# A change to a kernel

A Trainium2 kernel in Tile for eight cores. Each change is traced through the code before it is run; then its result is given, and at the end why.

## The inputs

From the reference program:

~~~python
kernel_name = 'mk_sandwich_d1_jaxref_r8_b0f2b5'
~~~

The reference program's inputs, by name, type and shape, before any split over the cores:

~~~text
L0_attn_x: bfloat16 [8, 256, 256]
L0_attn_Wq: bfloat16 [256, 256]
L0_attn_Wk: bfloat16 [256, 64]
L0_attn_Wv: bfloat16 [256, 64]
L0_attn_Wo: bfloat16 [256, 256]
L0_attn_b_out: bfloat16 [256]
L0_ffn_w_router: bfloat16 [8, 256]
L0_ffn_wg: bfloat16 [8, 640, 256]
L0_ffn_wu: bfloat16 [8, 640, 256]
L0_ffn_wd: bfloat16 [8, 256, 640]
L0_ffn_sg: bfloat16 [2, 640, 256]
L0_ffn_su: bfloat16 [2, 640, 256]
L0_ffn_sd: bfloat16 [2, 256, 640]
~~~

## The kernel

This version passes the check below.

~~~python
import numpy as np
import concourse.bass as bass
from concourse import mybir
F32 = mybir.dt.float32
BF = mybir.dt.bfloat16
H16 = mybir.dt.float16
ACT = mybir.ActivationFunctionType
ALU = mybir.AluOpType
AX = mybir.AxisListType
T, D, NH, NG, HD = 256, 256, 32, 8, 8
E, I = 8, 640
PMAX = 60000.0
FALLBACK = True
SCALE = 1.0 / np.sqrt(8.0)
NEG = -1.0e30
def input_shard_spec():
    return {"L0_attn_x": (("core_a", "core_b", "hbm"), None, None)}
def _consts():
    h = np.zeros((128, 1664), np.float32)
    h[:, 0:128] = np.eye(128)
    inv = 1.0 / 10000.0 ** (np.arange(0, HD, 2, dtype=np.float32) / HD)
    fr = np.outer(np.arange(T, dtype=np.float32), inv)
    p = np.arange(128)
    h[:, 128:128 + T] = np.cos(fr).T[p % 4]
    h[:, 128 + T:128 + 2 * T] = np.sin(fr).T[p % 4] * np.where(p % 8 < 4, -1.0, 1.0)[:, None]
    for k in range(4):
        h[:, 640 + 128 * k:768 + 128 * k] = ((p % 32) // 8 == k)[:, None]
        h[:, 1152 + 128 * k:1280 + 128 * k] = (p // 32 == k)[:, None]
    sel = np.zeros((128, 4, 128), np.float32)
    for j in range(4):
        for g in range(4):
            for d in range(8):
                sel[32 * g + 8 * j + d, j, 32 * g + d] = 1.0
    f = np.zeros((128, 142), np.float32)
    f[:, 0:128] = np.eye(128)
    for k in range(4):
        f[:, 128 + k] = (p % 32) // 8 == k
    f[:, 132] = p % 32 != 8
    f[:, 133] = -1.0 * (p % 32 == 8)
    for k in range(4):
        f[:, 134 + k] = p // 32 == k
    for tb in range(2):
        f[:, 138 + tb] = 1.0 / ((p + 128 * tb) * 2.0 ** -7 + 2.0 ** -14)
    b = np.zeros((128, 256), np.float32)
    b[:, 0:128] = np.where(p[None, :] > p[:, None], NEG, 0.0)
    b[:, 128:] = np.eye(128)
    return h, sel.reshape(128, 512), f, b
def kernel(tc, ins, outs):
    nc = tc.nc
    x_d = ins["L0_attn_x"]
    h_np, sel_np, f_np, b_np = _consts()
    import ml_dtypes
    ch_d = nc.inline_tensor(h_np.astype(np.float16), name="ch16")
    cs_d = nc.inline_tensor(sel_np.astype(np.float16), name="csel")
    cf_d = nc.inline_tensor(f_np, name="cf32")
    cb_d = nc.inline_tensor(b_np.astype(ml_dtypes.bfloat16), name="cbf")
    SYNC = mybir.DependencyInfo(mybir.DependencyClass.Sync, mybir.DependencyReason.DATA)
    with tc.sbuf_pool(name="w", bufs=1) as wp, tc.sbuf_pool(name="wk", bufs=3) as wk, \
            tc.psum_pool(name="ps", bufs=3) as ps:
        BUFS = {"s2": 3, "ms": 1, "pv": 1}
        def P(shape, dt, tag):
            return ps.tile(shape, dt, tag=tag, name=tag, bufs=BUFS[tag])
        def S2():
            return P([128, 2, 512], F32, "s2")
        MANUAL = {mybir.EngineType.PE, mybir.EngineType.Activation, mybir.EngineType.DVE, mybir.EngineType.Pool}
        msched = tc.manual_schedule(engines=MANUAL)
        msched.__enter__()
        res = wp.tile([128, 2, D + 2], BF, name="res")
        wz = wp.tile([128, 512], H16, name="wz")
        nc.vector.memset(wz[:], 0.0)
        wbank = P([128, 512], F32, "pv")
        def warm(n):
            for _ in range(n):
                nc.tensor.matmul(wbank[:], lhsT=wz[:, 0:128], rhs=wz[:], start=True, stop=True, skip_group_check=True)
        x_sb = wp.tile([128, 2, D], BF, name="x_sb")
        wq = wp.tile([128, 2, 256], BF, name="wq")
        wkk = wp.tile([128, 2, 64], BF, name="wkk")
        wv = wp.tile([128, 2, 64], BF, name="wv")
        ch = wp.tile([128, 640], H16, name="ch")
        cm = wp.tile([128, 2, 4, 128], H16, name="cm")
        cf = wp.tile([128, f_np.shape[1]], F32, name="cf")
        cb = wp.tile([128, 256], BF, name="cb")
        cs = wp.tile([128, 4, 128], H16, name="cs")
        wo = wp.tile([128, 2, 256], BF, name="wo")
        bo = wp.tile([1, 256], BF, name="bo")
        wr = wp.tile([8, 256], BF, name="wr")
        nc.sync.dma_start(out=x_sb[:, 0, :], in_=x_d[0, 0:128])
        nc.scalar.dma_start(out=wkk[:], in_=ins["L0_attn_Wk"].rearrange("(k p) c -> p k c", p=128))
        nc.sync.dma_start(out=wq[:], in_=ins["L0_attn_Wq"].rearrange("(k p) c -> p k c", p=128))
        nc.scalar.dma_start(out=ch[:], in_=ch_d[:, 0:640])
        nc.sync.dma_start(out=x_sb[:, 1, :], in_=x_d[0, 128:256])
        nc.scalar.dma_start(out=cm[:].rearrange("p a j t -> p (a j t)"), in_=ch_d[:, 640:1664])
        nc.sync.dma_start(out=wv[:], in_=ins["L0_attn_Wv"].rearrange("(k p) c -> p k c", p=128))
        def late_loads():
            nc.gpsimd.dma_start(out=wo[:], in_=ins["L0_attn_Wo"].rearrange("(k p) c -> p k c", p=128))
            nc.gpsimd.dma_start(out=bo[:], in_=ins["L0_attn_b_out"].rearrange("(o c) -> o c", o=1))
            nc.gpsimd.dma_start(out=cf[:], in_=cf_d[:, :])
            nc.gpsimd.dma_start(out=cb[:], in_=cb_d[:, :])
            nc.gpsimd.dma_start(out=wr[:], in_=ins["L0_ffn_w_router"][:, :])
            nc.gpsimd.dma_start(out=cs[:].rearrange("p j m -> p (j m)"), in_=cs_d[:, :])
        identh = ch[:, 0:128]
        cosT = ch[:, 128:128 + T]
        sinT = ch[:, 128 + T:128 + 2 * T]
        ident32 = cf[:, 0:128]
        lo = cf[:, 138:140]
        maskb = cb[:, 0:128]
        identb = cb[:, 128:256]
        nc.scalar.preload_act_table(ACT.Exp)
        nhalf = wp.tile([128, 2], F32, name="nhalf")
        nc.gpsimd.memset(nhalf[:], -0.5)
        econ = wp.tile([128, 8], F32, name="econ")
        nc.gpsimd.memset(econ[:], float(np.exp(1.0)))
        va = wp.tile([128, 2, NG, 9], H16, name="va")
        nc.gpsimd.memset(va[:, :, :, 8:9], 1.0)
        ones = wp.tile([1, 128], BF, name="ones")
        nc.gpsimd.memset(ones[:], 1.0)
        onec = wp.tile([128, 1], BF, name="onec")
        nc.gpsimd.memset(res[:, 0, D:D + 2], 0.0)
        nc.gpsimd.memset(onec[:], 1.0)
        rank = wp.tile([128, 8], F32, name="rank")
        for e in range(8):
            nc.gpsimd.memset(rank[:, e:e + 1], float(8 - e))
        warm(9)
        tri = wp.tile([128, 512], H16, name="tri")
        nc.gpsimd.memset(tri[:], 1.0)
        nc.gpsimd.affine_select(out=tri[:], in_=tri[:], pattern=[[0, 4], [1, 128]], compare_op=ALU.is_ge,
                                fill=0.0, base=0, channel_multiplier=-1)
        def ln_stats(src, name):
            mv = wk.tile([128, 2], F32, name=name + "mv")
            ve = wk.tile([128, 1], F32, name=name + "ve")
            rs = wk.tile([128, 1], F32, name=name + "rs")
            st = wk.tile([128, 6], F32, name=name + "st")
            first = nc.vector.bn_stats(out=st[:], in_=src)
            nc.vector.bn_aggr(out=mv[:], in_=st[:])
            nc.vector.tensor_scalar_add(out=ve[:], in0=mv[:, 1:2], scalar1=1e-5)
            nc.gpsimd.tensor_tensor(out=rs[:], in0=ve[:], in1=nhalf[:, 0:1], op=ALU.pow)
            return mv, rs, first
        wqk = wp.tile([128, 2, 2, 2, 256], BF, name="wqk")
        xnT = wp.tile([128, 2, T], H16, name="xnT")
        v1 = wq[:].rearrange("p k (h d) -> p k h d", d=8)
        kv = wkk[:].rearrange("p k (g d) -> p k g d", d=8)
        v2 = wqk[:, :, 1, 0, :].rearrange("p k (h d) -> p k h d", d=8)
        def ln1_apply(b, mv, rs):
            xn = wk.tile([128, D], H16, name="xn")
            nc.vector.tensor_scalar(out=xn[:], in0=x_sb[:, b, :], scalar1=mv[:, 0:1], scalar2=rs[:],
                                    op0=ALU.subtract, op1=ALU.mult)
            return xn
        def ln1_transpose(b, xn):
            tp = P([128, 2, 128], H16, "ms")
            for k in range(2):
                nc.tensor.transpose(tp[:, k, :], xn[:, 128 * k:128 * k + 128], identh)
            nc.scalar.copy(out=xnT[:, :, 128 * b:128 * b + 128], in_=tp[:])
        mv0, rs0, gate = ln_stats(x_sb[:, 0, :], "l1")
        for k in range(2):
            wka = wqk[:, k, 0, 1, :].rearrange("p (g j d) -> p g j d", g=8, j=4)
            wkr = wqk[:, k, 1, 1, :].rearrange("p (g j d) -> p g j d", g=8, j=4)
            nc.vector.tensor_copy(out=wka, in_=kv[:, k].unsqueeze(2).broadcast_to([128, 8, 4, 8]))
            nc.gpsimd.tensor_copy(out=wkr[:, :, :, 0:4], in_=kv[:, k, :, 4:8].unsqueeze(2).broadcast_to([128, 8, 4, 4]))
            nc.gpsimd.tensor_copy(out=wkr[:, :, :, 4:8], in_=kv[:, k, :, 0:4].unsqueeze(2).broadcast_to([128, 8, 4, 4]))
        nc.scalar.copy(out=v2[:, :, :, 0:4], in_=v1[:, :, :, 4:8])
        nc.scalar.copy(out=v2[:, :, :, 4:8], in_=v1[:, :, :, 0:4])
        xn0 = ln1_apply(0, mv0, rs0)
        ln1_transpose(0, xn0)
        warm(2)
        mv1, rs1, _ = ln_stats(x_sb[:, 1, :], "l1")
        xn1 = ln1_apply(1, mv1, rs1)
        late_loads()
        def tload(shape, name, src):
            t_ = wp.tile(shape, BF, name=name)
            i_ = nc.sync.dma_start_transpose(out=t_[:], in_=src)
            tc.add_manual_dep(i_.ins, gate.ins.name, SYNC, reason="weights after the first loads")
            return t_
        ffw = []
        for nm, e2 in [("s", 0)] + [("w", e) for e in range(4)]:
            g = tload([128, 2, 2 * I], f"{nm}g{e2}", ins[f"L0_ffn_{nm}g"][2 * e2:2 * e2 + 2].rearrange("e i h -> (e i) h"))
            u = tload([128, 2, 2 * I], f"{nm}u{e2}", ins[f"L0_ffn_{nm}u"][2 * e2:2 * e2 + 2].rearrange("e i h -> (e i) h"))
            d = tload([128, 5, 2 * D], f"{nm}d{e2}", ins[f"L0_ffn_{nm}d"][2 * e2:2 * e2 + 2].rearrange("e h i -> (e h) i"))
            ffw += [(g, u, d, 0), (g, u, d, 1)]
        qk = wp.tile([128, 2, 2, T], H16, name="qk")
        qbd = wp.tile([128, 2, 4, T], H16, name="qbd")
        kg = wp.tile([128, 2, 4, T], H16, name="kg")
        def project_pe(b):
            tsl = slice(128 * b, 128 * b + 128)
            pr = S2()
            prv = pr[:].rearrange("p a (q c t) -> p a q c t", q=2, c=2)
            for ar in (1, 0):
                for q in range(2):
                    for c in range(2):
                        for k in range(2):
                            w_ = wq[:, k, 128 * c:128 * c + 128] if (ar, q) == (0, 0) else wqk[:, k, ar, q, 128 * c:128 * c + 128]
                            nc.tensor.matmul(prv[:, ar, q, c, :], lhsT=w_, rhs=xnT[:, k, tsl], start=(k == 0), stop=(k == 1))
            return pr
        def rotary(b, pr):
            tsl = slice(128 * b, 128 * b + 128)
            r16 = wk.tile([128, 4, 128], H16, name="r16")
            nc.scalar.copy(out=r16[:], in_=pr[:, 1, :].rearrange("p (a t) -> p a t", a=4))
            t1 = wk.tile([128, 4, 128], H16, name="t1")
            nc.vector.tensor_tensor(out=t1[:], in0=pr[:, 0, :].rearrange("p (a t) -> p a t", a=4),
                                    in1=cosT[:, tsl].unsqueeze(1).broadcast_to([128, 4, 128]), op=ALU.mult)
            t2 = wk.tile([128, 4, 128], H16, name="t2")
            nc.vector.tensor_tensor(out=t2[:], in0=r16[:], in1=sinT[:, tsl].unsqueeze(1).broadcast_to([128, 4, 128]), op=ALU.mult)
            nc.vector.tensor_tensor(out=qk[:, :, :, tsl].rearrange("p q c t -> p (q c) t"), in0=t1[:], in1=t2[:], op=ALU.add)
            for hf in range(2):
                nc.vector.tensor_tensor(out=kg[:, hf, :, tsl], in0=qk[:, 1, hf, tsl].unsqueeze(1).broadcast_to([128, 4, 128]),
                                        in1=cm[:, 1], op=ALU.mult)
                nc.vector.tensor_tensor(out=qbd[:, hf, :, tsl], in0=qk[:, 0, hf, tsl].unsqueeze(1).broadcast_to([128, 4, 128]),
                                        in1=cm[:, 0], op=ALU.mult)
        def project_v(b):
            tsl = slice(128 * b, 128 * b + 128)
            v = P([128, 64], F32, "ms")
            for k in range(2):
                nc.tensor.matmul(v[:], lhsT=xnT[:, k, tsl], rhs=wv[:, k, :], start=(k == 0), stop=(k == 1))
            nc.scalar.copy(out=va[:, b, :, 0:8], in_=v[:].rearrange("p (g d) -> p g d", d=8))
        pr0 = project_pe(0)
        rotary(0, pr0)
        ln1_transpose(1, xn1)
        pr1 = project_pe(1)
        rotary(1, pr1)
        project_v(0)
        project_v(1)
        ctxT = wp.tile([128, 2, T], H16, name="ctxT")
        x1 = wp.tile([128, 2, D], F32, name="x1")
        xfT = wp.tile([128, 2, T], F32, name="xfT")
        xbT = wp.tile([128, 2, T], BF, name="xbT")
        every = wp.tile([128, 2, 8, D + 2], BF, name="every")
        okt = wp.tile([128, 2, NH], BF, name="okt")
        comb = wp.tile([128, 2, 8], F32, name="comb")
        wrT = wp.tile([128, 2, 8], F32, name="wrT")
        acc = wp.tile([128, 2, D], F32, name="acc")
        jobs = [[(0, u // 4, u % 4, 0), (0, (u + 1) // 4, (u + 1) % 4, 0)] for u in range(0, 8, 2)]
        jobs += [[(1, u // 4, u % 4, 0), (1, u // 4, u % 4, 1)] for u in range(8)]
        pts, pvt = {}, {}
        def S(i):
            st = S2()
            for z, (tb, hf, gg, sb) in enumerate(jobs[i]):
                nc.tensor.matmul(st[:, z, :], lhsT=kg[:, hf, gg, 128 * sb:128 * sb + 128],
                                 rhs=qbd[:, hf, :, 128 * tb:128 * tb + 128], start=True, stop=True, skip_group_check=True)
            pt = wk.tile([128, 2, 512], H16, name="pt", bufs=6)
            nc.scalar.activation(out=pt[:], in_=st[:], func=ACT.Exp, scale=float(SCALE))
            z0 = 0 if tb == 0 else 1
            sel = pt[:, z0:2, :].rearrange("p z (j t) -> p (z j) t", j=4)
            if i in (1, 2, 3):
                sel = pt[:, 1, :].rearrange("p (j t) -> p j t", j=4)
                nc.vector.tensor_tensor(out=pt[:, 0, :], in0=pt[:, 0, :], in1=tri[:], op=ALU.mult)
                z0 = 1
            nc.gpsimd.affine_select(out=sel, in_=sel, pattern=[[0, 4 * (2 - z0)], [1, 128]], compare_op=ALU.is_ge,
                                    fill=0.0, base=0, channel_multiplier=-1)
            pts[i] = pt
        def V(i):
            pt = pts[i]
            for z, (tb, hf, gg, sb) in enumerate(jobs[i]):
                if sb != tb:
                    continue
                if tb not in pvt:
                    pvt[tb] = P([128, NH, 9], F32, "pv")
                for j in range(4):
                    for s2 in range(tb + 1):
                        nc.tensor.matmul(pvt[tb][:, 16 * hf + 4 * gg + j, :], lhsT=pt[:, s2 if tb else z, 128 * j:128 * j + 128],
                                         rhs=va[:, s2, 4 * hf + gg, :], start=(s2 == 0), stop=(s2 == tb))
        def check(tb, rc):
            hi = wk.tile([128, NH], F32, name="hi")
            nc.vector.tensor_scalar(out=hi[:], in0=rc[:], scalar1=1.0 / PMAX, scalar2=None, op0=ALU.is_ge)
            nc.vector.scalar_tensor_tensor(out=okt[:, tb, :], in0=rc[:], scalar=lo[:, tb:tb + 1], in1=hi[:],
                                           op0=ALU.is_le, op1=ALU.mult)
        def post(tb, pv):
            tsl = slice(128 * tb, 128 * tb + 128)
            rc = wk.tile([128, NH], F32, name="rc")
            nc.vector.reciprocal(out=rc[:], in_=pv[:, :, 8])
            ctx = wk.tile([128, NH, 8], H16, name="ctx")
            nc.vector.tensor_tensor(out=ctx[:], in0=pv[:, :, 0:8], in1=rc[:].unsqueeze(2).broadcast_to([128, NH, 8]), op=ALU.mult)
            yield
            cp = P([128, 2, 128], H16, "ms")
            for k in range(2):
                nc.tensor.transpose(cp[:, k, :], ctx[:].rearrange("p h d -> p (h d)")[:, 128 * k:128 * k + 128], identh)
            nc.vector.tensor_copy(out=ctxT[:, :, tsl], in_=cp[:])
            yield
            ao = P([128, D], F32, "ms")
            nc.tensor.matmul(ao[:], lhsT=ones[:], rhs=bo[:], start=True, stop=False)
            for k in range(2):
                nc.tensor.matmul(ao[:], lhsT=ctxT[:, k, tsl], rhs=wo[:, k, :], start=False, stop=(k == 1))
            mv, rs, _ = ln_stats(ao[:], "l2")
            yield
            an = wk.tile([128, D], F32, name="an")
            nc.vector.tensor_scalar(out=an[:], in0=ao[:], scalar1=mv[:, 0:1], scalar2=rs[:], op0=ALU.subtract, op1=ALU.mult)
            nc.vector.tensor_tensor(out=x1[:, tb, :], in0=an[:], in1=x_sb[:, tb, :], op=ALU.add)
            mv, rs, _ = ln_stats(x1[:, tb, :], "l3")
            yield
            xnf = wk.tile([128, D], F32, name="xnf")
            nc.vector.tensor_scalar(out=xnf[:], in0=x1[:, tb, :], scalar1=mv[:, 0:1], scalar2=rs[:],
                                    op0=ALU.subtract, op1=ALU.mult)
            yield
            xp = P([128, 2, 128], F32, "ms")
            for k in range(2):
                nc.tensor.transpose(xp[:, k, :], xnf[:, 128 * k:128 * k + 128], ident32)
            nc.vector.tensor_copy(out=xbT[:, :, tsl], in_=xp[:])
            nc.vector.tensor_copy(out=xfT[:, :, tsl], in_=xp[:])
            yield
            lg = P([128, 8], F32, "ms")
            for k in range(2):
                nc.tensor.matmul(lg[:], lhsT=xfT[:, k, tsl], rhs=wrT[:, k, :], start=(k == 0), stop=(k == 1))
            nl = wk.tile([128, 8], F32, name="nl")
            nc.vector.tensor_scalar_mul(out=nl[:], in0=lg[:], scalar1=-1.0)
            sc = wk.tile([128, 8], F32, name="sc")
            nc.gpsimd.tensor_tensor(out=sc[:], in0=econ[:], in1=nl[:], op=ALU.pow)
            yield
            nc.vector.tensor_scalar_add(out=sc[:], in0=sc[:], scalar1=1.0)
            nc.vector.reciprocal(out=sc[:], in_=sc[:])
            cur = sc
            sels = []
            for r in range(2):
                mx = wk.tile([128, 1], F32, name="mx")
                nc.vector.reduce_max(out=mx[:], in_=cur[:], axis=AX.X)
                eq = wk.tile([128, 8], F32, name="eq")
                nc.vector.scalar_tensor_tensor(out=eq[:], in0=cur[:], scalar=mx[:], in1=rank[:], op0=ALU.is_equal, op1=ALU.mult)
                k1 = wk.tile([128, 1], F32, name="k1")
                nc.vector.reduce_max(out=k1[:], in_=eq[:], axis=AX.X)
                oh = wk.tile([128, 8], F32, name="oh")
                nc.vector.tensor_scalar(out=oh[:], in0=eq[:], scalar1=k1[:], scalar2=None, op0=ALU.is_equal)
                sels.append((mx, oh))
                if r == 0:
                    cur = wk.tile([128, 8], F32, name="cur2")
                    nc.vector.scalar_tensor_tensor(out=cur[:], in0=oh[:], scalar=-4.0, in1=sc[:], op0=ALU.mult, op1=ALU.add)
                yield
            tot = wk.tile([128, 1], F32, name="tot")
            nc.vector.tensor_tensor(out=tot[:], in0=sels[0][0][:], in1=sels[1][0][:], op=ALU.add)
            nc.vector.reciprocal(out=tot[:], in_=tot[:])
            sel = wk.tile([128, 8], F32, name="sel")
            nc.vector.tensor_tensor(out=sel[:], in0=sels[0][1][:], in1=sels[1][1][:], op=ALU.add)
            nc.vector.scalar_tensor_tensor(out=comb[:, tb, :], in0=sel[:], scalar=tot[:], in1=sc[:], op0=ALU.mult, op1=ALU.mult)
            yield
            check(tb, rc)
        def step(g, n=1):
            for _ in range(n):
                next(g, None)
        ORDER = [(0, 0), (1, 0), (2, 0), (0, 1), (1, 1), (2, 1), (3, 0), (4, 0), (3, 1), (4, 1)]
        def ffn(order):
            act = {}
            chunks = [(tb, 2 * p + q, c) for p, tb in order for q in range(2) for c in range(5)]
            pend = []
            seen = []
            def down(tb, n):
                if n == 0:
                    return
                ns = (0, 1) if n == 1 else (n,)
                y = P([128, D], F32, "ms" if len(seen) > 11 and len(seen) % 2 else "pv")
                seen.append(n)
                for m in ns:
                    _, _, dT, q = ffw[m]
                    for c in range(5):
                        nc.tensor.matmul(y[:], lhsT=act[tb, m, c], rhs=dT[:, c, D * q:D * q + D],
                                         start=(m == ns[0] and c == 0), stop=(m == n and c == 4))
                if n == 1:
                    nc.vector.tensor_copy(out=acc[:, tb, :], in_=y[:])
                else:
                    nc.vector.scalar_tensor_tensor(out=acc[:, tb, :], in0=y[:], scalar=comb[:, tb, n - 2:n - 1],
                                                   in1=acc[:, tb, :], op0=ALU.mult, op1=ALU.add)
                if n == 9:
                    final[0](tb)
            for i in range(0, len(chunks), 4):
                gu = S2()
                grp = chunks[i:i + 4]
                for z, (tb, n, c) in enumerate(grp):
                    gT, uT, _, q = ffw[n]
                    for a, w in ((0, gT), (1, uT)):
                        for k in range(2):
                            nc.tensor.matmul(gu[:, a, 128 * z:128 * z + 128], lhsT=w[:, k, I * q + 128 * c:I * q + 128 * c + 128],
                                             rhs=xbT[:, k, 128 * tb:128 * tb + 128], start=(k == 0), stop=(k == 1))
                m = 128 * len(grp)
                s_ = wk.tile([128, 512], BF, name="silu")
                nc.scalar.activation(out=s_[:, 0:m], in_=gu[:, 0, 0:m], func=ACT.Silu)
                a_ = wk.tile([128, 512], BF, name="act", bufs=10)
                nc.vector.tensor_tensor(out=a_[:, 0:m], in0=s_[:, 0:m], in1=gu[:, 1, 0:m], op=ALU.mult)
                for z, key in enumerate(grp):
                    act[key] = a_[:, 128 * z:128 * z + 128]
                if pend:
                    down(*pend.pop(0))
                for tb, n, c in grp:
                    if c == 4:
                        pend.append((tb, n))
                yield
            for key in pend:
                down(*key)
        final = [None]
        def exchange(every, res, f):
            with tc.collective(replica_groups=[list(range(8))], shared_outs=[every[:]], sems=2) as cc:
                def fin(tb):
                    mv, rs, _ = ln_stats(acc[:, tb, :], "l4")
                    fn = wk.tile([128, D], F32, name="fn")
                    nc.vector.tensor_scalar(out=fn[:], in0=acc[:, tb, :], scalar1=mv[:, 0:1], scalar2=rs[:],
                                            op0=ALU.subtract, op1=ALU.mult)
                    nc.vector.tensor_tensor(out=res[:, tb, 0:D], in0=fn[:], in1=x1[:, tb, :], op=ALU.add)
                    cc.remote_dma_broadcast_einops(every[:, tb], res[:, tb, :], remote_sem=cc.sems[tb], repeat="R p f -> S p R f")
                    cc.wait_inc(cc.sems[tb], 16, acquire=[every[:, tb]])
                    nc.sync.dma_start(out=outs[0].rearrange("r (b p) d -> b p r d", p=128)[tb], in_=every[:, tb, :, 0:D])
                final[0] = fin
                for _ in f:
                    pass
        for i in range(4):
            S(i)
        wrp = P([128, 2, 8], BF, "ms")
        for k in range(2):
            nc.tensor.transpose(wrp[:, k, :], wr[:, 128 * k:128 * k + 128], identb[0:8, 0:8])
        nc.vector.tensor_copy(out=wrT[:], in_=wrp[:])
        S(4)
        V(0)
        S(5)
        V(1)
        S(6)
        V(2)
        S(7)
        V(3)
        p0 = post(0, pvt[0])
        step(p0)
        S(8)
        step(p0)
        V(4)
        S(9)
        step(p0)
        V(5)
        S(10)
        V(6)
        step(p0)
        S(11)
        V(7)
        step(p0)
        V(8)
        V(9)
        idle = S2()
        for _ in range(3):
            nc.tensor.matmul(idle[:, 0, :], lhsT=wz[:, 0:128], rhs=wz[:], start=True, stop=True, skip_group_check=True)
        V(10)
        step(p0)
        V(11)
        p1 = post(1, pvt[1])
        f = ffn(ORDER)
        for n0, n1 in [(0, 1), (1, 1), (0, 1), (1, 1), (2, 1), (1, 1), (0, 1), (0, 1), (0, 1), (0, 1), (0, 1), (0, 1), (0, 1)]:
            step(p1, n1)
            step(p0, n0)
            step(f)
        okf = wp.tile([128, 1], F32, name="okf")
        nc.vector.reduce_sum(out=okf[:], in_=okt[:].rearrange("p a b -> p (a b)"), axis=AX.X)
        nc.vector.tensor_scalar(out=res[:, 1, D:D + 2], in0=okf[:].broadcast_to([128, 2]), scalar1=float(2 * NH), scalar2=None,
                                op0=ALU.not_equal)
        exchange(every, res, f)
        msched.__exit__(None, None, None)
        anyb = wp.tile([128, 1], BF, name="anyb")
        nc.vector.reduce_max(out=anyb[:], in_=every[:, 1, :, D], axis=AX.X)
        okp = P([1, 1], F32, "ms")
        nc.tensor.matmul(okp[:], lhsT=anyb[:], rhs=onec[:], start=True, stop=True)
        bad = wp.tile([1, 1], mybir.dt.int32, name="bad")
        nc.vector.tensor_copy(out=bad[:], in_=okp[:])
        def safe_attention(tb, kaug, pv):
            tsl = slice(128 * tb, 128 * tb + 128)
            nj = 4 if tb == 0 else 2
            for hf in range(2):
                mt = wp.tile([128, 4, 128], BF, name=f"m{tb}{hf}")
                nc.gpsimd.memset(mt[:], 0.0)
                for gg in range(4):
                    rows = slice(32 * gg, 32 * gg + 32)
                    for j0 in range(0, 4, nj):
                        s_ = S2()[:, 0, :].rearrange("p (j s) -> p j s", j=nj)
                        nc.tensor.matmul(s_[:, :, 128 * tb:128 * tb + 128], lhsT=identb,
                                         rhs=maskb.unsqueeze(1).broadcast_to([128, nj, 128]),
                                         start=True, stop=True, skip_group_check=True)
                        for jj in range(nj):
                            nc.tensor.matmul(s_[:, jj, :], lhsT=qbd[rows, hf, j0 + jj, tsl], rhs=qk[rows, 1, hf, 0:512 // nj],
                                             start=False, stop=True, skip_group_check=True)
                        nc.vector.reduce_max(out=mt[:, j0:j0 + nj, 32 * gg + 8], in_=s_, axis=AX.X)
                rp = P([128, 4, 128], F32, "ms")
                for j in range(4):
                    nc.tensor.matmul(rp[:, j, :], lhsT=cs[:, j, :], rhs=qk[:, 0, hf, tsl], start=True, stop=False)
                    nc.tensor.matmul(rp[:, j, :], lhsT=mt[:, j, :], rhs=identb, start=False, stop=True)
                qa = wk.tile([128, 4, 128], H16, name="qa")
                nc.scalar.copy(out=qa[:], in_=rp[:])
                for gg in range(4):
                    rows = slice(32 * gg, 32 * gg + 32)
                    pts = []
                    for sb in range(tb + 1):
                        st = S2()
                        nc.tensor.matmul(st[:, 0, :], lhsT=kaug[rows, hf, 128 * sb:128 * sb + 128], rhs=qa[rows],
                                         start=True, stop=True)
                        pt = wk.tile([128, 4, 128], H16, name="spt", bufs=6)
                        nc.scalar.activation(out=pt[:], in_=st[:, 0, :].rearrange("p (j t) -> p j t", j=4), func=ACT.Exp, scale=float(SCALE))
                        if sb == tb:
                            nc.gpsimd.affine_select(out=pt[:], in_=pt[:], pattern=[[0, 4], [1, 128]], compare_op=ALU.is_ge,
                                                    fill=0.0, base=0, channel_multiplier=-1)
                        pts.append(pt)
                    for j in range(4):
                        h = 16 * hf + 4 * gg + j
                        for sb in range(tb + 1):
                            nc.tensor.matmul(pv[:, h, :], lhsT=pts[sb][:, j, :], rhs=va[:, sb, 4 * hf + gg, :],
                                             start=(sb == 0), stop=(sb == tb))
        if FALLBACK:
            unsafe = nc.values_load(bad[0:1, 0:1], min_val=0, max_val=128)
            with tc.If(unsafe > 0, preferred_fallthrough_block=False, name="unsafe"):
                kaug = wp.tile([128, 2, T], H16, name="kaug")
                nc.vector.tensor_scalar(out=kaug[:], in0=qk[:, 1], scalar1=cf[:, 132:133], scalar2=cf[:, 133:134],
                                        op0=ALU.mult, op1=ALU.add)
                for tb in range(2):
                    pv = P([128, NH, 9], F32, "pv")
                    safe_attention(tb, kaug, pv)
                    for _ in post(tb, pv):
                        pass
                res2 = wp.tile([128, 2, D + 2], BF, name="res2")
                nc.vector.memset(res2[:, :, D:D + 2], 0.0)
                every2 = wp.tile([128, 2, 8, D + 2], BF, name="every2")
                exchange(every2, res2, ffn(ORDER))
~~~

## The check

Each version is built for the chip and then run in the instruction-level simulator with its race detector on. The run must end, and the outputs must be finite and agree with the reference within bounds. A version can fail by a data race, a semaphore race, a deadlock, NaN or inf, wrong values, a read of memory that it has not written, or a refusal by the build. The simulator fills memory that was never written with NaN and refuses most reads of bytes that still belong to an earlier tile. Tile gives a tile its slot at its first write; tiles of one tag take their slots in the order in which the code first writes them, while other ready work may be reordered; a deadlock over slots is found when the kernel is built.

## Change 1, to the kernel above

~~~diff
--- before.py
+++ after.py
@@ -289,17 +289,18 @@
             nc.vector.tensor_scalar(out=xnf[:], in0=x1[:, tb, :], scalar1=mv[:, 0:1], scalar2=rs[:],
                                     op0=ALU.subtract, op1=ALU.mult)
             yield
-            xp = P([128, 2, 128], F32, "ms")
+            xl = P([128, 512], F32, "ms")
+            xp = xl[:, 0:256].rearrange("p (k t) -> p k t", k=2)
             for k in range(2):
                 nc.tensor.transpose(xp[:, k, :], xnf[:, 128 * k:128 * k + 128], ident32)
-            nc.vector.tensor_copy(out=xbT[:, :, tsl], in_=xp[:])
-            nc.vector.tensor_copy(out=xfT[:, :, tsl], in_=xp[:])
-            yield
-            lg = P([128, 8], F32, "ms")
+            nc.vector.tensor_copy(out=xbT[:, :, tsl], in_=xp)
+            nc.vector.tensor_copy(out=xfT[:, :, tsl], in_=xp)
+            yield
+            lg = xl[:, 256:264]
             for k in range(2):
-                nc.tensor.matmul(lg[:], lhsT=xfT[:, k, tsl], rhs=wrT[:, k, :], start=(k == 0), stop=(k == 1))
+                nc.tensor.matmul(lg, lhsT=xfT[:, k, tsl], rhs=wrT[:, k, :], start=(k == 0), stop=(k == 1))
             nl = wk.tile([128, 8], F32, name="nl")
-            nc.vector.tensor_scalar_mul(out=nl[:], in0=lg[:], scalar1=-1.0)
+            nc.vector.tensor_scalar_mul(out=nl[:], in0=lg, scalar1=-1.0)
             sc = wk.tile([128, 8], F32, name="sc")
             nc.gpsimd.tensor_tensor(out=sc[:], in0=econ[:], in1=nl[:], op=ALU.pow)
             yield
@@ -356,6 +357,12 @@
                                                    in1=acc[:, tb, :], op0=ALU.mult, op1=ALU.add)
                 if n == 9:
                     final[0](tb)
+            def gate_up(grp, s_, gu, m):
+                a_ = wk.tile([128, 512], BF, name="act", bufs=10)
+                nc.vector.tensor_tensor(out=a_[:, 0:m], in0=s_[:, 0:m], in1=gu[:, 1, 0:m], op=ALU.mult)
+                for z, key in enumerate(grp):
+                    act[key] = a_[:, 128 * z:128 * z + 128]
+            prev = None
             for i in range(0, len(chunks), 4):
                 gu = S2()
                 grp = chunks[i:i + 4]
@@ -368,16 +375,20 @@
                 m = 128 * len(grp)
                 s_ = wk.tile([128, 512], BF, name="silu")
                 nc.scalar.activation(out=s_[:, 0:m], in_=gu[:, 0, 0:m], func=ACT.Silu)
-                a_ = wk.tile([128, 512], BF, name="act", bufs=10)
-                nc.vector.tensor_tensor(out=a_[:, 0:m], in0=s_[:, 0:m], in1=gu[:, 1, 0:m], op=ALU.mult)
-                for z, key in enumerate(grp):
-                    act[key] = a_[:, 128 * z:128 * z + 128]
+                if prev:
+                    gate_up(*prev)
                 if pend:
                     down(*pend.pop(0))
-                for tb, n, c in grp:
-                    if c == 4:
-                        pend.append((tb, n))
+                if prev:
+                    for tb, n, c in prev[0]:
+                        if c == 4:
+                            pend.append((tb, n))
+                prev = (grp, s_, gu, m)
                 yield
+            gate_up(*prev)
+            for tb, n, c in prev[0]:
+                if c == 4:
+                    pend.append((tb, n))
             for key in pend:
                 down(*key)
         final = [None]
@@ -414,29 +425,28 @@
         S(8)
         step(p0)
         V(4)
+        step(p0)
         S(9)
-        step(p0)
         V(5)
         S(10)
+        step(p0)
         V(6)
-        step(p0)
         S(11)
         V(7)
-        step(p0)
         V(8)
         V(9)
         idle = S2()
         for _ in range(3):
             nc.tensor.matmul(idle[:, 0, :], lhsT=wz[:, 0:128], rhs=wz[:], start=True, stop=True, skip_group_check=True)
         V(10)
-        step(p0)
+        step(p0, 2)
         V(11)
         p1 = post(1, pvt[1])
         f = ffn(ORDER)
         for n0, n1 in [(0, 1), (1, 1), (0, 1), (1, 1), (2, 1), (1, 1), (0, 1), (0, 1), (0, 1), (0, 1), (0, 1), (0, 1), (0, 1)]:
             step(p1, n1)
+            step(f)
             step(p0, n0)
-            step(f)
         okf = wp.tile([128, 1], F32, name="okf")
         nc.vector.reduce_sum(out=okf[:], in_=okt[:].rearrange("p a b -> p (a b)"), axis=AX.X)
         nc.vector.tensor_scalar(out=res[:, 1, D:D + 2], in0=okf[:].broadcast_to([128, 2]), scalar1=float(2 * NH), scalar2=None,
~~~

### Trace

1. Hunks in order.
 - `post`, router part: `xp` (tag "ms") and `lg` (tag "ms") become two slices of one tile `xl = P([128, 512], F32, "ms")`. Columns 0:256 hold the transposes and 256:264 hold the logits. 512 fp32 values are 2 KiB, one PSUM bank.
 - `ffn`, helper: the gating multiply moves into `gate_up`, which allocates "act" (bufs=10) and reads "silu" (bufs=3) and `gu` (tag "s2", bufs=3).
 - `ffn`, loop: `gate_up` and the append to `pend` run one group late through `prev`, with a flush after the loop.
 - Main sequence: `step(p0)` calls move among the S and V calls, and `step(p0, 2)` stands after V(10).
 - Interleaved loop: the order becomes `step(p1, n1)`, `step(f)`, `step(p0, n0)`.

2. Segments of `post`, counted by `yield`:
 - 1: `rc`, `ctx`.
 - 2: `cp` ("ms"), copied to ctxT.
 - 3: `ao` ("ms") and its statistics.
 - 4: `an` reads `ao`; `x1`.
 - 5: `xnf`.
 - 6: `xl` ("ms") transposes and the two copies.
 - 7: `lg` matmuls into `xl`, `nl`, the pow.
 - 8 and 9: the two top-1 rounds.
 - 10: `comb`.
 - 11: `check`.

 In the old code the tile of segment 6 died within segment 6. Now `xl` lives until `nc.vector.tensor_scalar_mul(out=nl[:], in0=lg, scalar1=-1.0)` in segment 7.

3. Operands of `xl`. The transposes write fp32 at columns 0:128 and 128:256, and `lg` starts at byte 1024 of the bank. Could `start=True` on the logits damage the transposes? The Trainium skill's PSUM page says a first matmul clears the written bits of the whole 2 KiB bank, not the data. Nothing accumulates onto columns 0:256 afterwards, and both vector copies feed the logits through `xfT`. The second logit matmul finds the bits set by the first and adds. The values close.

4. p0 before the loop. `step(p0)` after `post(0, ...)` runs segment 1; after S(8), segment 2; after V(4), segment 3; after S(10), segment 4; `step(p0, 2)` runs segments 5 and 6. `ao` spans segments 3 and 4, with S(9), V(5) and S(10) between them. Those use "s2" and pvt[1] under "pv", not "ms", so that span closes. Segment 6 first writes `xl` of block 0, which takes the single "ms" slot (`"ms": 1`). Then V(11) runs on "pv" only. At loop entry p0 stands after segment 6, so `xl` of block 0 still has its logits ahead of it.

5. Loop by hand.
 - Trip 1, (0, 1): p1 segment 1 touches no PSUM slot of "ms". `step(f)` issues group 0 into "s2". p0 takes no step.
 - Trip 2, (1, 1): `step(p1, 1)` runs p1 segment 2, whose `cp = P([128, 2, 128], H16, "ms")` is first written by `nc.tensor.transpose(cp[:, k, :], ...)`. Only after that and `step(f)` does `step(p0, 1)` run segment 7, with `nc.tensor.matmul(lg, ...)` into `xl` of block 0.

 Question: can `cp` of block 1 get a slot at that point? The tag has one, and `xl` of block 0 owns it. Its release depends on all its accessors, including the logit matmuls and the `nl` read, which the code writes later.

6. Could the logit matmuls overtake `cp`? `MANUAL` contains `mybir.EngineType.PE`, and `tc.manual_schedule(engines=MANUAL)` is entered before all of this and left only after `exchange`. The PE stream therefore keeps the written order: `cp` transposes of block 1, then group 1 of the ffn, then the logits of block 0. The reorder window that the Trainium skill's TensorE page describes pulls only weight loads forward; matmuls stay in program order. The `cp` transpose waits for the release of `xl`; that release waits for `nl`; `nl` waits for logit matmuls queued on PE behind the `cp` transpose. The cycle is closed.

7. Was the same interleaving harmless before? In the printed passing code `xp` ended with its copies in segment 6 and `lg` was a fresh tile first written in segment 7, so `cp` of block 1 fitted between them in the order xp, cp, lg. Merging the two tiles is what makes `cp` fall inside one lifetime. Swapping `step(f)` and `step(p0, n0)` does not matter, since `step(p1, n1)` is first in both.

8. Block 1's own `xl`: segment 6 at trip 6, segment 7 at trip 7. Between them come `step(f)` and p0 segment 11. `down` uses "ms" only once `len(seen) > 11`, far later, and segment 11 uses no PSUM. That span closes.

9. Lagged gating. At group i, `gu` of i and of i-1 are live: two of three "s2" slots, and two of three "silu" slots. `pend` by hand: at i=2 `gate_up` does group 1 and (0,0) is appended; at i=3 it is popped as a no-op and (0,1) appended; at i=4 `down(0, 1)` runs with groups 0 to 2 written, and (0,2) is appended; at i=5 `down(0, 2)` runs. At i=4 the live "act" tiles are groups 0 to 3, under ten. The flush after the loop gates the last group before the remaining `down` calls, so every key of `act` exists when read.

10. Does `down(0, 2)` read `comb[:, 0, 0]` before it is written? Group i=5 is trip 6. p0 runs segment 7 at trip 2, 8 at trip 4, 9 and 10 at trip 5, 11 at trip 6. `comb` is written at trip 5, one trip ahead, even with `step(f)` now before `step(p0, n0)`. For block 1, xbT is written at trip 6 and chunk 30 is first used in group 7, trip 8. Its `comb` comes at trip 10, ahead of any scaled `down` for block 1. These close.

11. Weighing: the logits, the lagged gating and the comb order hold up. The lifetime of `xl` of block 0 does not: with one "ms" slot and a fixed PE order, block 1's `cp` sits between its first and last writes. This is certain on every schedule that keeps the PE order and would be met while slots are assigned in the build, before any value is computed. The forecast is a slot deadlock.

Verdict before the run: it deadlocks (chance of passing: 4 in 100).

### Result

The version deadlocked.

~~~text
concourse.bass_interp.DeadlockException: Deadlock detected!
Tile ms_555 (needed by I-556, InstMatmult from kernel.py::274) is waiting for a slot of tag 'ms' (without tag= or offset=, a tile's tag is its name) of pool 'ps' (bufs=1); all of that tag's slots are held by ms_519.
If the tiles on a line above must be live at the same time, raise bufs= for their tag or give some of them another tag.
Core 0, ins I-557, InstMatmult from kernel.py::274 deadlocked waiting for instruction I-556, InstMatmult from kernel.py::274 to start in instruction I-557
Core 0, ins I-558, InstTensorCopy from kernel.py::275 deadlocked waiting for instruction I-556, InstMatmult from kernel.py::274 to complete in instruction I-558
Core 0, ins I-558, InstTensorCopy from kernel.py::275 deadlocked waiting for instruction I-557, InstMatmult from kernel.py::274 to complete in instruction I-558
Core 0, ins I-560, InstMatmult from kernel.py::373 deadlocked waiting for instruction I-557, InstMatmult from kernel.py::274 to start in instruction I-560
Core 0, ins I-561, InstMatmult from kernel.py::373 deadlocked waiting for instruction I-560, InstMatmult from kernel.py::373 to start in instruction I-561
Core 0, ins I-562, InstMatmult from kernel.py::373 deadlocked waiting for instruction I-561, InstMatmult from kernel.py::373 to start in instruction I-562
Core 0, ins I-564, InstMatmult from kernel.py::373 deadlocked waiting for instruction I-563, InstMatmult from concourse/kernel
~~~

## Trying a fix

Steps 5 and 6 found it. `ms_555` at line 274 is block 1's `cp`; the holder `ms_519` is, by that count, block 0's `xl`. A repair must put segment 7 of `p0` ahead of `cp`; moving one `p0` step to trip 1 does so and keeps the merged tile.

~~~diff
--- before.py
+++ after.py
@@ -444,5 +444,5 @@
         p1 = post(1, pvt[1])
         f = ffn(ORDER)
-        for n0, n1 in [(0, 1), (1, 1), (0, 1), (1, 1), (2, 1), (1, 1), (0, 1), (0, 1), (0, 1), (0, 1), (0, 1), (0, 1), (0, 1)]:
+        for n0, n1 in [(1, 1), (0, 1), (0, 1), (1, 1), (2, 1), (1, 1), (0, 1), (0, 1), (0, 1), (0, 1), (0, 1), (0, 1), (0, 1)]:
             step(p1, n1)
             step(f)
~~~

Trip 1 now issues block 0's logits and the `nl` read, so `xl` is free before trip 2 writes `cp`. Block 1's `ao` spans trips 3 and 4 with no other "ms" tile between, and its `xl` spans trips 6 and 7. `p0` still takes five steps, with `comb` written at trip 5 before `down(0, 2)` at trip 6. What remains is a fault in the lagged gating that the deadlock hid; its slot counts stay within three and ten. Chance of passing: 92 in 100.

The patched version passed the check.

The run confirms that block 0's logits issued in trip 1 leave the "ms" slot free for `cp`, and the lagged gating showed no fault in this run; the patched version was not run on a chip. The patch cures the fault. The try's "must" is too strong: keeping `lg` a separate tile, or holding back `p1`, would also keep `cp` out of the lifetime of `xl`. The patch gives up one ffn group between segments 6 and 7 of block 0: group 0 remains, group 1 now follows. The fallback runs each `post` to its end, so nothing there needs mending.

## Why change 1 failed

The rule is that a tile of a one-slot tag must reach its last use before the code first writes another tile of that tag, when a fixed engine order keeps that last use behind the new write. It comes from the one slot in `BUFS`, the order kept by `manual_schedule`, and the message.

Before the change `xp` ended inside segment 6 and `lg` was a separate tile, written and read inside segment 7.

On a chip. The build stops while the instructions are being ordered, so no program exists and nothing reaches a chip.

The trace in hindsight. The forecast was right, and by the right cause; steps 5 and 6 decided it. One clause of step 3 is false: only the copy to `xfT` feeds the logits, while the copy to `xbT` feeds the gate and up matmuls of `ffn`. The step's conclusion about the written bits does not rest on it. The patched version keeps the lagged gating and block 1's `xl` span, so its pass agrees with steps 8 and 9. Of step 10's trip numbers for p0, the new pairs change only that of segment 7, from trip 2 to trip 1.

To carry over. When two tiles of a one-slot tag are merged into one that lives across a `yield`, list in issue order each other first write of that tag between the merged tile's first write and last use, including those from the other interleaved generator.
